# A change to a kernel

A Trainium2 kernel in Tile. Each change is traced through the code before it is run; then its result is given, and at the end why.

## The inputs

From the reference program:

~~~python
kernel_name = 'mk_gnn_preln_d2_gnn_r8_20d13c'
~~~

The reference program's inputs, by name, type and shape:

~~~text
x: float32 [1250, 512]
src: int32 [20000]
dst: int32 [20000]
L0_gnn_norm1_g: float32 [512]
L0_gnn_norm1_b: float32 [512]
L0_gnn_norm2_g: float32 [512]
L0_gnn_norm2_b: float32 [512]
L0_gnn_W_conv: float32 [512, 512]
L0_gnn_b_conv: float32 [512]
L0_gnn_Wq: float32 [512, 512]
L0_gnn_Wk: float32 [512, 512]
L0_gnn_Wv: float32 [512, 512]
L0_gnn_Wo: float32 [512, 512]
L0_gnn_proj: float32 [256, 64]
L1_gnn_eps: float32 []
L1_gnn_W1: float32 [512, 1024]
L1_gnn_b1: float32 [1024]
L1_gnn_g1: float32 [1024]
L1_gnn_be1: float32 [1024]
L1_gnn_W2: float32 [1024, 512]
L1_gnn_b2: float32 [512]
L1_gnn_g2: float32 [512]
L1_gnn_be2: float32 [512]
~~~

## The kernel

This version passes the check below. Parts that the changes do not touch are left out, as marked.

~~~python
import itertools
from contextlib import ExitStack
from types import SimpleNamespace
import concourse.bass as bass
import concourse.tile as tile
from concourse import bass_isa, mybir
from concourse.bass import ds
from concourse.masks import make_identity
from concourse._compat import with_exitstack
F32 = mybir.dt.float32
F16 = mybir.dt.float16
F32R = mybir.dt.float32r
I32 = mybir.dt.int32
I16 = mybir.dt.int16
AF = mybir.ActivationFunctionType
ALU = mybir.AluOpType
AX = mybir.AxisListType
PSUM = bass.MemoryType.PSUM
N, D, E = 1250, 512, 20000
HID = 2 * D
KD = D // 128
KH = HID // 128
TOK = 256
HEADS, DH, M = 8, 64, 256
NSPLIT = [(0, 417), (417, 417), (834, 416)]
ESPLIT = [(0, 418), (418, 416), (834, 416)]
BSPLIT = [(0, 512), (512, 512), (1024, 226)]
EPS = 1e-5
KEPS = 1e-6
S = 128
NJ = -(-N // S)
ROWS = [min(S, N - j * S) for j in range(NJ)]
NT = TOK // 128
TG = 10
NGR = N // TG
# ... lines 36 to 42 stand in the diff
TB = 50
BG = TB // TG
HN = 626
NH = HN // 2
P = 125
NB = N // P
NG, NC = 20, 8
W = 128
NW = -(-N // W)
NP = N + W
@with_exitstack
def sorted_graph(ctx: ExitStack, tc: tile.TileContext, ed, x, n1g, n1b, n2g, n2b, wconv, bconv,
                 wq, wk, wv, wo, proj, eps, w1, b1, g1, be1, w2, b2, g2, be2, out):
    nc = tc.nc
    const = ctx.enter_context(tc.tile_pool(name="const", bufs=1))
    nat = ctx.enter_context(tc.tile_pool(name="nat", bufs=1))
    tmp = ctx.enter_context(tc.tile_pool(name="tmp", bufs=2))
    ident, epsc = ed.ident, ed.epsc
    order = tc.keep_in_program_order
    def weight(w, name, pool, tag, **kw):
        k, n = w.shape[0] // 128, w.shape[1]
        t = pool.tile([128, k, n], F32, name=name, tag=tag, **kw)
        nc.sync.dma_start(t, w.rearrange("(k p) n -> p k n", p=128))
        return t
    def layernorm_relu(s, groups, d, done):
        mv = tmp.tile([S, NJ, 2], F32, name="ln_mv")
        rs = tmp.tile([S, NJ], F32, name="ln_rs")
        nb = tmp.tile([S, NJ], F32, name="ln_nb")
        nc.gpsimd.memset(mv, 1.0)
        for js in groups:
            for j in js:
                st = tmp.tile([S, 6], F32, name="ln_st")
                nc.vector.bn_stats(st[:ROWS[j]], s[:ROWS[j], j, :])
                nc.vector.bn_aggr(mv[:ROWS[j], j, :], st[:ROWS[j]])
            g = slice(js[0], js[-1] + 1)
            nc.scalar.activation(rs[:, g], mv[:, g, 1], AF.Sqrt, bias=epsc, scale=1.0)
            nc.vector.reciprocal(rs[:, g], rs[:, g])
            nc.vector.scalar_tensor_tensor(nb[:, g], mv[:, g, 0], -1.0, rs[:, g], op0=ALU.mult, op1=ALU.mult)
            for j in js:
                n = ROWS[j]
                t = d(j)
                nc.scalar.activation(t[:n], s[:n, j, :], AF.Relu, bias=nb[:n, j:j + 1], scale=rs[:n, j:j + 1])
                done(j, t)
    def halves(hi, lo, t):
        nc.scalar.copy(hi, t)
        nc.vector.tensor_tensor(lo, t, hi.bitcast(F32), ALU.subtract)
    def keep_up(n, ps):
        for _ in range(n):
            nc.tensor.matmul(ps, ed.zeros[:, :128], ed.zeros, start=True, stop=True)
    def quarters(t):
        k, n = t.shape[1] // 2, t.shape[2] // 2
        return {(i, j): t[:, j * k:(j + 1) * k, i * n:(i + 1) * n] for i in range(2) for j in range(2)}
    def affine(sb, st, g, b, shift=None):
        mv = tmp.tile([128, 2], F32, name="mv")
        r = tmp.tile([128, 2], F32, name="r")
        nc.vector.bn_aggr(mv, st.rearrange("p i s -> p (i s)"))
        nc.scalar.activation(r[:, 0:1], mv[:, 1:2], AF.Sqrt, bias=epsc, scale=1.0)
        if shift is not None:
            nc.vector.tensor_tensor(mv[:, 0:1], mv[:, 0:1], shift, ALU.add)
        nc.vector.reciprocal(r[:, 0:1], r[:, 0:1])
        nc.vector.tensor_tensor(r[:, 1:2], r[:, 0:1], negT[:, g:g + 1], ALU.mult)
        nc.vector.tensor_tensor(sb[:, 0:1], r[:, 0:1], vT[:, g:g + 1], ALU.mult)
        nc.vector.scalar_tensor_tensor(sb[:, 1:2], mv[:, 0:1], r[:, 1:2], vT[:, b:b + 1], op0=ALU.mult, op1=ALU.add)
    hT = nat.tile([128, KD, N], F32, name="hT", tag="T")
    wide = ctx.enter_context(ExitStack())
    adjp = wide.enter_context(tc.tile_pool(name="adj", bufs=1, side="right"))
    adj = adjp.tile([S, NJ, N], F32R, name="adj")
    hip = wide.enter_context(tc.tile_pool(name="hi", bufs=1, side="right"))
    x1 = hip.tile([S, NJ, D], F32, name="x1", tag="hi")
    att = wide.enter_context(ExitStack())
    ap1 = att.enter_context(tc.tile_pool(name="att", bufs=1))
    ap2 = att.enter_context(tc.tile_pool(name="att2", bufs=2))
    mm = att.enter_context(tc.tile_pool(name="mm", bufs=4, space=PSUM))
    sc = att.enter_context(tc.tile_pool(name="scores", bufs=1, space=PSUM))
    build = ExitStack()
    edge = build.enter_context(tc.tile_pool(name="edge", bufs=1, side="right"))
    ohp = build.enter_context(tc.tile_pool(name="onehot", bufs=2, side="right"))
    accp = build.enter_context(tc.tile_pool(name="acc", bufs=2, space=PSUM))
    def load_x(t, js):
        for j in js:
# ... lines 123 to 126 left out
    load_x(x1, range(NT, NJ))
    wvt = weight(wv, "v", ap2, "w", bufs=1)
    vectors = dict(n1g=n1g, n1b=n1b, n2g=n2g, n2b=n2b, bconv=bconv, b1=b1, g1=g1, be1=be1, b2=b2, g2=g2, be2=be2)
    rows = sum(v.shape[0] // 128 for v in vectors.values())
# ... lines 131 to 134 left out
    for name, v in vectors.items():
        k = v.shape[0] // 128
# ... lines 137 to 145 left out
    va = ap1.tile([128, NT, HEADS, DH + 1], F32, name="va")
    nc.gpsimd.memset(va, 1.0)
    prow, kcol = (t.rearrange("p (b q) i -> p b q i", q=BG) for t in (ed.prow, ed.kcol))
    def onehots(bt, parts=(BG,)):
        op = ohp.tile([128, BG, S, 2], F16, name="op")
        ok = ohp.tile([128, BG, NJ * TG, 2], F16, name="ok")
        q = 0
        for n in parts:
            qs = slice(q, q + n)
            for t, keys, iota in ((op, prow, ed.iop), (ok, kcol, ed.iok)):
                shape = [128, n, iota.shape[1], 2]
                i = nc.vector.tensor_tensor(t[:, qs], iota.unsqueeze(1).to_broadcast(shape),
                                            keys[:, bt, qs].unsqueeze(2).to_broadcast(shape), ALU.is_equal)
# ... lines 159 to 162 left out
    def count(bt, op, ok):
        acc = accp.tile([S, NJ, TB], F32, name="acc")
        for q in range(BG):
            for i in range(2):
                nc.tensor.matmul(acc[:, :, q * TG:(q + 1) * TG], op[:, q, :, i],
                                 ok[:, q, :, i].rearrange("p (j t) -> p j t", t=TG),
                                 start=(q == 0 and i == 0), stop=(q == BG - 1 and i == 1), skip_group_check=True)
        nc.scalar.copy(adj[:, :, bt * TB:(bt + 1) * TB], acc)
    def transposed(j, t):
# ... lines 172 to 175 left out
        nc.scalar.copy(hT[:, :, j * S:j * S + n], ps[:, :, :n])
    def nodes(js):
        layernorm_relu(x1, [js], lambda j: tmp.tile([S, D], F32, name="hn", tag="row"), transposed)
    def first_nodes():
        for j in range(NT):
            transposed(j, ed.x0[:, j, :])
    def features(wt, name):
        tT = ap1.tile([128, KD, TOK], F32, name=f"{name}T", tag="tT")
        dg = ap1.tile([128, NT, HEADS], F32, name=f"{name}_dg")
        pd = mm.tile([HEADS, TOK], F32, name="mm")
        for b in range(KD):
# ... lines 187 to 192 left out
            nc.scalar.activation(tT[:, b, :], ps, AF.Copy, scale=DH ** -0.25)
            sq = ap2.tile([128, TOK], F32, name="sq")
            nc.scalar.activation(sq, tT[:, b, :], AF.Square)
# ... lines 196 to 198 left out
        nc.scalar.copy(d8, pd)
        yield
        ps = mm.tile([128, NT, HEADS], F32, name="mm")
        for t in range(NT):
# ... lines 203 to 212 left out
    kf = ap1.tile([128, NT, HEADS, M], F32, name="kf")
    kmx = ap1.tile([128, NT, HEADS], F32, name="kmx")
    pairs = [(t, b) for t in range(NT) for b in range(KD)]
# ... lines 216 to 219 left out
    def normed(j, engine):
        n = ROWS[j]
        xn = ap2.tile([128, KD, S], F32, name="xn")
        for f in range(KD):
            src, gain, shift = hT[:, f, j * S:j * S + n], gc[:, 0, f:f + 1], gc[:, 1, f:f + 1]
            if engine is nc.scalar:
                nc.scalar.activation(xn[:, f, :n], src, AF.Identity, bias=shift, scale=gain)
# ... lines 227 to 229 left out
    def beside():
# ... lines 231 to 234 left out
        nc.scalar.copy(projT, ps)
        yield
        more = iter(range(NT, NJ))
        def node():
            for j in more:
                nodes([j])
                break
        keys = features(ed.wk, "k")
        try:
            while True:
                next(keys)
# ... lines 246 to 249 left out
        wqt = ed.wk
# ... lines 251 to 253 left out
        nc.scalar.copy(vT, ps)
# ... lines 255 to 260 left out
        for n, (t, b) in enumerate(pairs):
            ps = scores(kT, t, b)
            o = 2 * b
            nc.scalar.copy(kf[:, t, o:o + 2, :], ps)
# ... lines 265 to 268 left out
            if b == KD - 1:
                nc.scalar.copy(va[:, t, :, :DH], pv.rearrange("p (h d) -> p h d", d=DH))
# ... lines 271 to 287 left out
        nc.scalar.activation(gc[:, 0, :], gmv[:, :, 1], AF.Sqrt, bias=epsc, scale=1.0)
# ... lines 289 to 291 left out
        nc.tensor.matmul(kmall, km8.to_broadcast([HEADS, 128]), ident[:HEADS, :HEADS], start=True, stop=True)
        kb = ap1.tile([128, NT, HEADS], F32, name="kb")
        for t in range(NT):
            nc.vector.scalar_tensor_tensor(kb[:, t, :], kmall, -1.0, kdg[:, t, :], op0=ALU.mult, op1=ALU.subtract)
# ... lines 296 to 298 left out
        nc.vector.tensor_tensor(gc[:, 1, :], col["n1b"], gc[:, 1, :], ALU.subtract)
        yield
        todo = iter([(t, o) for t in range(NT) for o in range(HEADS)])
        def exponentials(n):
            for t, o in itertools.islice(todo, n):
                nc.scalar.activation(kf[:, t, o, :], kf[:, t, o, :], AF.Exp, bias=kb[:, t, o:o + 1], scale=1.0)
# ... lines 305 to 315 left out
        exponentials(NT * HEADS)
    qT = []
    rest = beside()
    rest = beside()
    nbt = N // TB
    ahead = onehots(0, (2, 3))
    next(rest)
    for bt in range(nbt):
        oh, ahead = ahead, onehots(bt + 1, (BG,) if bt else (2, 3)) if bt + 1 < nbt else None
        count(bt, *oh)
        if bt % 4 != 3:
            next(rest, None)
    for _ in rest:
# ... lines 329 to 332 left out
    hi = hip.tile([S, NJ, D], F32R, name="hi", tag="hi")
    lo = lop.tile([S, NJ, D], F32R, name="lo", tag="lo")
# ... lines 335 to 354 left out
    ao = ap1.tile([128, NT, HEADS, DH], F32, name="ao")
    qfs, qfTs = {}, {}
    def keyvalue(mb, q4):
        ps = mm.tile([128, 4, DH + 1], F32, name="mm")
        for i in range(4):
            hd = 4 * q4 + i
            for t in range(NT):
                nc.tensor.matmul(ps[:, i, :], kf[:, t, hd, mb * 128:(mb + 1) * 128], va[:, t, hd, :],
                                 start=(t == 0), stop=(t == NT - 1))
        nc.vector.tensor_copy(kv[:, mb, 4 * q4:4 * q4 + 4, :], ps)
    qT, qdg = qT
    def query(n):
# ... lines 367 to 371 left out
        nc.vector.scalar_tensor_tensor(qb, qb, -1.0, qdg[:, t, o:o + 2], op0=ALU.mult, op1=ALU.subtract)
        qf = qfs[n] = ap2.tile([128, 2, M], F32, name="qf")
        for i in range(2):
            nc.scalar.activation(qf[:, i, :], ps[:, i, :], AF.Exp, bias=qb[:, i:i + 1], scale=1.0)
        nc.vector.tensor_scalar(qf, qf, M ** -0.5, KEPS, op0=ALU.mult, op1=ALU.add)
    def turn(n):
# ... lines 378 to 382 left out
        nc.scalar.copy(qfTs[n], pT)
# ... lines 384 to 398 left out
    for i in range(len(pairs) + 2):
# ... lines 400 to 406 left out
        for j in range(2 * i + 1, min(2 * i + 3, NJ)):
# ... lines 408 to 415 left out
    for f in range(KD):
        ps = mm.tile([128, TOK], F32, name="mm")
        for t in range(NT):
            nc.tensor.transpose(ps[:, t * 128:(t + 1) * 128],
                                ao[:, t, 2 * f:2 * f + 2, :].rearrange("p h d -> p (h d)"), ident)
        nc.scalar.copy(aT[:, f, :], ps)
    for b in range(KD):
# ... lines 423 to 426 left out
        bias = col["bconv"][:, b:b + 1]
        nc.scalar.activation(end, ps[:, TOK - 1:], AF.Identity, bias=bias, scale=1.0)
        nc.vector.scalar_tensor_tensor(hT[:, b, :TOK], hT[:, b, :TOK], bias, ps, op0=ALU.add, op1=ALU.add)
        nc.scalar.activation(hT[:, b, TOK:], hT[:, b, TOK:], AF.Identity, bias=end, scale=1.0)
# ... lines 431 to 435 left out
    xs = p2.tile([S, NJ, D], F32, name="xs")
    load_x(xs, range(NJ))
    def add_rows(f):
        fs = slice(f * 128, (f + 1) * 128)
        for j0 in range(0, NJ, 4):
            js = range(j0, min(j0 + 4, NJ))
# ... lines 442 to 451 left out
    st2 = p2.tile([S, NJ, 3, 6], F32, name="st2")
# ... lines 453 to 457 left out
    for f in range(KD):
        fs = slice(f * 128, (f + 1) * 128)
        st = tmp.tile([128, 3, 6], F32, name="st")
        for i, (n0, n) in enumerate(BSPLIT if f == KD - 1 else ESPLIT):
            c = slice(n0, n0 + n)
            ps = banks.pop(0)[:, :n] if banks else mm.tile([128, n], F32, name="mm")
            for part in (hi, lo):
                if part is lo and i == 1 and f > 0:
                    add_rows(f - 1)
                for j, k in enumerate(ROWS):
                    nc.tensor.matmul(ps, part[:k, j, fs], adj[:k, j, c],
                                     start=(part is hi and j == 0), stop=(part is lo and j == NJ - 1))
# ... lines 470 to 476 left out
            if f == KD - 1 and i == 0:
                early(range(6, NJ))
# ... lines 479 to 482 left out
        if f < KD - 1:
            nc.scalar.activation(hT[:, f, :], hT[:, f, :], AF.Identity, bias=sb[:, 1:2], scale=sb[:, 0:1])
    for n0, n in ((0, 128), (128, 384), (1024, 226)):
        nc.scalar.activation(hT[:, f, n0:n0 + n], hT[:, f, n0:n0 + n], AF.Identity, bias=sb[:, 1:2], scale=sb[:, 0:1])
# ... lines 487 to 493 left out
    s1 = ed.x0
    nc.gpsimd.tensor_tensor(s1, left1[1, 0], left1[1, 1], ALU.add)
    nc.gpsimd.tensor_tensor(left1[1, 0], left1[0, 0], left1[1, 0], ALU.subtract)
    h2 = p2.tile([S, NJ, D], F32, name="h2", tag="h2")
    hi = hip.tile([S, NJ, D], F32R, name="hi", tag="hi")
    lo = lop.tile([S, NJ, D], F32R, name="lo", tag="lo")
    zT = nat.tile([128, KD, 2 * HN], F32, name="zT", tag="T")
    nc.gpsimd.memset(zT[:, :, N:], 0.0)
    mv = tmp.tile([S, NJ, 2], F32, name="ln_mv")
    rs = tmp.tile([S, NJ], F32, name="ln_rs")
    nb = tmp.tile([S, NJ], F32, name="ln_nb")
# ... lines 505 to 509 left out
    for g in groups:
# ... lines 511 to 515 left out
        if g[0] == 0 or g[-1] == NJ - 1:
# ... lines 517 to 524 left out
    def root(g):
        w = slice(g[0], g[-1] + 1)
        nc.scalar.activation(rs[:, w], mv[:, w, 1], AF.Sqrt, bias=epsc, scale=1.0)
    def lows(j):
        n = ROWS[j]
        order(nc.vector.tensor_tensor(lo[:n, j, :], h2[:n, j, :], hi[:n, j, :].bitcast(F32), ALU.subtract))
    def quick(j, meanwhile):
        d = tmp.tile([S, D], F32, name="d", tag="row")
        order(nc.vector.tensor_scalar(d, xs[:, j, :], mv[:, j, 0:1], 0.0, op0=ALU.subtract, op1=ALU.max))
        order(nc.vector.reciprocal(rs[:, j:j + 1], rs[:, j:j + 1]))
        order(nc.vector.tensor_scalar(hi[:, j, :], d, rs[:, j:j + 1], None, op0=ALU.mult))
        nc.scalar.activation(h2[:, j, :], d, AF.Copy, scale=rs[:, j:j + 1])
        meanwhile()
    def first():
# ... lines 539 to 550 left out
    quick(0, first)
    quick(1, second)
    for g, after in zip(groups[2:], groups[3:] + ((),)):
        w = slice(g[0], g[-1] + 1)
        order(nc.vector.reciprocal(rs[:, w], rs[:, w]))
        order(nc.vector.scalar_tensor_tensor(nb[:, w], mv[:, w, 0], -1.0, rs[:, w], op0=ALU.mult, op1=ALU.mult))
        for j in g:
            n = ROWS[j]
            for t in (hi, h2):
                nc.scalar.activation(t[:n, j, :], xs[:n, j, :], AF.Relu, bias=nb[:n, j:j + 1], scale=rs[:n, j:j + 1])
# ... lines 561 to 567 left out
    def turn_rows(t, ps):
# ... lines 569 to 574 left out
        nc.scalar.copy(zT[:, :, t * S:t * S + n], ps[:, :, :n])
    def add_sources(t, j, ps, parts):
        n, k = ROWS[t], ROWS[j]
        for part in parts:
            nc.tensor.matmul(ps[:n], adj[:k, j, t * S:t * S + n], part[:k, j, :],
                             start=(part is hi and j == 0), stop=(part is lo and j == NJ - 1))
    gate = tmp.tile([128, 1], F32, name="gate")
    sums = {t: mm.tile([S, D], F32, name="mm") for t in range(6)}
    for j in range(NJ):
# ... lines 584 to 586 left out
    for t in range(6, NJ):
        sums[t] = mm.tile([S, D], F32, name="mm")
        for j in range(NJ):
# ... lines 590 to 594 left out
        for j in range(3 * (t - 6), min(3 * (t - 6) + 3, NJ)):
            n = ROWS[j]
            order(nc.gpsimd.tensor_tensor(xs[:n, j, :], xs[:n, j, :], h2[:n, j, :], ALU.add))
    late = [(t, sums[t]) for t in range(NJ - 2, NJ)]
# ... lines 599 to 605 left out
    def sums_right(engine, r, t1, t2, t3):
        add(engine, t3, r[1, 1], r[1, 0], ALU.subtract)
        add(engine, t2, t3, r[0, 0], ALU.add)
        add(engine, t1, r[1, 0], r[0, 0], ALU.subtract)
    class Dense:
# ... lines 611 to 615 left out
        def multiply(self, p, ks=None, halves=(0, 1)):
            left, right = self.ops[p]
            n = left.shape[1]
            banks, m = self.B if p in (2, 3, 5) else self.A, self.m
            for i in halves:
                for k in range(n) if ks is None else ks:
# ... lines 622 to 629 left out
        def keep(self, p, i):
            t = self.kept[p] = p4.tile([128, 2, NH], F32, name="kept", bufs=4)
            for c in range(2):
                nc.scalar.activation(t[:, c, :], self.A[c], AF.Identity, bias=self.part(i, 0, c)[1], scale=1.0)
# ... lines 634 to 642 left out
        def after(self, p, direct=False):
# ... lines 644 to 654 left out
            elif p == 4:
                for c in range(2):
                    o, b, st, _ = self.part(1, 0, c)
                    nc.scalar.activation(o, self.A[c], AF.Identity, bias=b, scale=1.0)
# ... lines 659 to 672 left out
    add(nc.gpsimd, s2, s1, left1[0, 0], ALU.subtract)
    add(nc.gpsimd, s4, left1[0, 1], s2, ALU.subtract)
# ... lines 675 to 679 left out
    def relu(d, i):
        f, sb = d.norm(i, "g1", "be1")
        nc.scalar.activation(hid[:, f, :], hid[:, f, :], AF.Relu, bias=sb[:, 1:2], scale=sb[:, 0:1])
    sw = None
    later = []
    for m0 in (0, 2):
        d = {c: Dense(ops1, m, KH // 2, hid, "b1") for c, m in zip("ab", (m0, m0 + 1))}
        for p, c in ((1, "a"), (2, "a"), (1, "b"), (2, "b"), (6, "a"), (6, "b"), (5, "a"), (5, "b"), (7, "a"), (7, "b"),
# ... lines 688 to 690 left out
            if late and p == 2:
# ... lines 692 to 694 left out
                add(nc.vector, tz[:, 2], r[0, 1], tz[:, 0], ALU.subtract)
            if p == 4:
                relu(d[c], 1)
            if m0 and (p, c) == (4, "b"):
                sw = p4.tile([128, 3, KH // 2, D // 2], F32, name="sw", tag="tz")
                add(nc.vector, sw[:, 0], left2[1, 0], left2[1, 1], ALU.add)
                add(nc.vector, sw[:, 1], sw[:, 0], left2[0, 0], ALU.subtract)
# ... lines 702 to 709 left out
    add(nc.vector, left2[1, 0], left2[0, 0], left2[1, 0], ALU.subtract)
    add(nc.vector, sw[:, 2], left2[0, 1], sw[:, 1], ALU.subtract)
    def apply(o, sb):
        for i, (n0, n) in enumerate(BSPLIT):
            c = o[:, n0:n0 + n]
            if i == 1:
                nc.scalar.activation(c, c, AF.Identity, bias=sb[:, 1:2], scale=sb[:, 0:1])
# ... lines 717 to 747 left out
    for ks in (ready, [KH // 2 - 1]):
        for d in (a, b):
            for p in (1, 2):
                d.multiply(p, ks)
            if ks != ready:
                d.after(1)
                d.after(2)
    for k in range(KH // 2):
        add(nc.vector, rh[0, 1][:, k, :], rh[0, 1][:, k, :], th[:, 0, k, :], ALU.subtract)
# ... lines 757 to 766 left out
    b.after(4, direct=True)
# ... lines 768 to 777 left out
def any_graph(ctx: ExitStack, tc: tile.TileContext, ed, x, src, dst, n1g, n1b, n2g, n2b, wconv, bconv,
             wq, wk, wv, wo, proj, eps, w1, b1, g1, be1, w2, b2, g2, be2, out):
    nc = tc.nc
    const = ctx.enter_context(tc.tile_pool(name="const", bufs=1))
    nat = ctx.enter_context(tc.tile_pool(name="nat", bufs=1))
    tmp = ctx.enter_context(tc.tile_pool(name="tmp", bufs=2))
# ... lines 784 to 786 left out
    ones = const.tile([128, 128], F32)
    nc.vector.memset(ones, 1.0)
    epsc = const.tile([128, 1], F32)
    nc.vector.memset(epsc, EPS)
    def row(v, name, pool=const):
        t = pool.tile([P, v.shape[0]], F32, name=name)
        nc.sync.dma_start(t, bass.AP(tensor=v.tensor, offset=v.offset, ap=[[0, P], [1, v.shape[0]]]))
        return t
    def weight(w, name, pool, tag):
        k, n = w.shape[0] // 128, w.shape[1]
# ... lines 797 to 799 left out
    def shared(w):
        nc.sync.dma_start(ed.wk, w.rearrange("(k p) n -> p k n", p=128))
        return ed.wk
    def layernorm_relu(s, d):
        st = tmp.tile([P, NB, 6], F32, name="ln_st")
        mv = tmp.tile([P, NB, 2], F32, name="ln_mv")
        rs = tmp.tile([P, NB], F32, name="ln_rs")
        for j in range(NB):
            nc.vector.bn_stats(st[:, j, :], s[:, j, :])
            nc.vector.bn_aggr(mv[:, j, :], st[:, j, :])
            nc.scalar.activation(rs[:, j:j + 1], mv[:, j, 1:2], AF.Sqrt, bias=epsc[:P], scale=1.0)
            nc.vector.reciprocal(rs[:, j:j + 1], rs[:, j:j + 1])
            nc.vector.tensor_scalar(d[:, j, :], s[:, j, :], mv[:, j, 0:1], rs[:, j:j + 1],
                                    op0=ALU.subtract, op1=ALU.mult)
            nc.scalar.activation(d[:, j, :], d[:, j, :], AF.Relu)
    def batchnorm_stats(t, g, in_place):
        mu = stat.tile([P, D], F32, name="stat")
        for j in range(NB):
            nc.tensor.matmul(mu, ones[:P, :P], t[:, j, :], start=(j == 0), stop=(j == NB - 1))
        nc.scalar.activation(mu, mu, AF.Copy, scale=1.0 / N)
        s = stat.tile([P, D], F32, name="stat")
        for j in range(NB):
            c = t[:, j, :] if in_place else tmp.tile([P, D], F32, name="c", tag="row")
            nc.vector.tensor_tensor(c, t[:, j, :], mu, ALU.subtract)
            sq = tmp.tile([P, D], F32, name="sq")
            nc.scalar.activation(sq, c, AF.Square)
            nc.tensor.matmul(s, ones[:P, :P], sq, start=(j == 0), stop=(j == NB - 1))
        sd = tmp.tile([P, D], F32, name="bn_sd", bufs=1)
        nc.scalar.activation(sd, s, AF.Sqrt, bias=epsc[:P], scale=1.0 / N)
# ... lines 829 to 839 left out
    edge = p1.enter_context(tc.tile_pool(name="edge", bufs=1))
    ohp = p1.enter_context(tc.tile_pool(name="onehot", bufs=3))
    mm = p1.enter_context(tc.tile_pool(name="mm", bufs=3, space=PSUM))
    iot = edge.tile([P, N], F16, name="iot")
    ends = edge.tile([P, 2, NG, NC], F32, name="ends")
    table = edge.tile([P, NW, NG, 2, NC], F16, name="table")
    base = edge.tile([1, NW * NG], I32, name="base")
    last = edge.tile([1, 1], I32, name="last")
    with tc.tile_pool(name="prep", bufs=1) as prep:
        raw = []
        for v, name in ((dst, "dst"), (src, "src")):
            t = prep.tile([NG, NC * P], I32, name=f"{name}_i")
            nc.sync.dma_start(t, v.rearrange("(g e) -> g e", g=NG))
            raw.append(t)
        for j in range(NB):
            nc.sync.dma_start(xs[:, j, :], x[j * P:(j + 1) * P, :])
        nc.gpsimd.iota(iot, pattern=[[1, N]], base=0, channel_multiplier=0,
                       allow_small_or_imprecise_dtypes=True)
        woff = prep.tile([P, NW, NG], F32, name="woff")
        nc.gpsimd.iota(woff, pattern=[[W, NW], [0, NG]], base=0, channel_multiplier=0,
# ... lines 860 to 862 left out
        for t, name in zip(raw, ("dst", "src")):
# ... lines 864 to 879 left out
        nc.tensor.matmul(ps, ones[:NG, :P], diag, start=True, stop=True)
# ... lines 881 to 883 left out
        nc.vector.tensor_tensor(win, woff, lim[:, 0:1, :].to_broadcast([P, NW, NG]), ALU.add)
        nc.vector.tensor_scalar(win, win, float(N), None, op0=ALU.min)
        nc.vector.tensor_copy(base, win[0:1].rearrange("p w g -> p (w g)"))
        nc.vector.tensor_copy(ends[:, 0], cols[1])
        for w in range(NW):
            nc.vector.tensor_tensor(table[:, w, :, 1, :], cols[0],
                                    win[:, w, :].unsqueeze(2).to_broadcast([P, NG, NC]), ALU.subtract)
# ... lines 891 to 893 left out
        nc.vector.tensor_tensor(span, lim[0:1, 1, :], lim[0:1, 0, :], ALU.subtract)
        widest = prep.tile([1, 1], F32, name="widest")
        nc.vector.tensor_reduce(widest, span, AX.X, ALU.max)
        extra = prep.tile([1, 1], I32, name="extra")
        nc.vector.tensor_copy(extra, widest)
        nc.vector.tensor_scalar(extra, extra, W.bit_length() - 1, None, op0=ALU.logical_shift_right)
        nc.vector.tensor_scalar(last, extra, float(NG), float(NG), op0=ALU.mult, op1=ALU.add)
    def count_edges(accp, s, d, b):
        acc = accp.tile([P, 12 * W], F32, name="acc")
        for k in range(NC):
            oh = ohp.tile([P, N + W], F16, name="oh")
            nc.vector.tensor_scalar(oh[:, :N], iot, s[:, k:k + 1], None, op0=ALU.is_equal)
            nc.vector.tensor_scalar(oh[:, N:], iot[:, :W], d[:, k:k + 1], None, op0=ALU.is_equal)
            for j in range(NB):
                nc.tensor.matmul(acc[:, j * W:(j + 1) * W], oh[:, j * P:(j + 1) * P], oh[:, N:],
# ... lines 909 to 911 left out
        nc.vector.tensor_tensor(a, acc[:, :NB * W].rearrange("p (j w) -> p j w", w=W), a, ALU.add)
    layernorm_relu(xs, h)
    with tc.tile_pool(name="acc", bufs=1, space=PSUM) as accp:
        for g in range(NG):
            b = nc.vector.value_load(base[0:1, g:g + 1], min_val=0, max_val=N)
# ... lines 917 to 922 left out
    NT = TOK // 128
    hT = ap1.tile([128, KD, TOK], F32, name="hT")
    for f in range(KD):
# ... lines 926 to 929 left out
        nc.scalar.copy(hT[:, f, :], ps)
# ... lines 931 to 937 left out
    nc.scalar.copy(projT, ps)
# ... lines 939 to 944 left out
    def features(w, name):
        wt = shared(w)
        tT = ap1.tile([128, KD, TOK], F32, name=f"{name}T", tag="tT")
        dg = ap1.tile([128, NT, HEADS], F32, name=f"{name}_dg")
        for b in range(KD):
# ... lines 950 to 953 left out
            nc.scalar.activation(tT[:, b, :], ps, AF.Copy, scale=DH ** -0.25)
        ps = mm.tile([128, NT, KD, 2], F32, name="mm")
        for b in range(KD):
            sq = ap2.tile([128, TOK], F32, name="sq")
            nc.scalar.activation(sq, tT[:, b, :], AF.Square)
            for t in range(NT):
                nc.tensor.matmul(ps[:, t, b, :], sq[:, t * 128:(t + 1) * 128], half, start=True, stop=True)
        for t in range(NT):
# ... lines 962 to 970 left out
    kdg, kscores = features(wk, "k")
    kf = ap1.tile([128, NT, HEADS, M], F32, name="kf")
    kmx = ap1.tile([128, NT, HEADS], F32, name="kmx")
    for t in range(NT):
        for a in range(2):
            for bb in range(2):
                ps = kscores(t, a, bb)
                o = a * KD + 2 * bb
                nc.scalar.copy(kf[:, t, o:o + 2, :], ps)
# ... lines 980 to 984 left out
    kb = ap1.tile([128, NT, HEADS], F32, name="kb")
    for t in range(NT):
        nc.vector.scalar_tensor_tensor(kb[:, t, :], kmall, -1.0, kdg[:, t, :], op0=ALU.mult, op1=ALU.subtract)
        for o in range(HEADS):
            nc.scalar.activation(kf[:, t, o, :], kf[:, t, o, :], AF.Exp, bias=kb[:, t, o:o + 1], scale=1.0)
        nc.vector.tensor_scalar(kf[:, t], kf[:, t], M ** -0.5, KEPS, op0=ALU.mult, op1=ALU.add)
    wt = shared(wv)
    va = ap1.tile([128, NT, HEADS, DH + 1], F32, name="va")
    nc.gpsimd.memset(va, 1.0)
    for t in range(NT):
# ... lines 995 to 998 left out
        nc.scalar.copy(va[:, t, :, :DH], ps.rearrange("p (h d) -> p h d", d=DH))
    kv = ap1.tile([128, 2, HEADS, DH + 1], F32, name="kv")
    for mb in range(2):
        for q4 in range(2):
            ps = mm.tile([128, 4, DH + 1], F32, name="mm")
            for i in range(4):
                hd = 4 * q4 + i
                for t in range(NT):
                    nc.tensor.matmul(ps[:, i, :], kf[:, t, at(hd), mb * 128:(mb + 1) * 128], va[:, t, hd, :],
                                     start=(t == 0), stop=(t == NT - 1))
            nc.vector.tensor_copy(kv[:, mb, 4 * q4:4 * q4 + 4, :], ps)
    qdg, qscores = features(wq, "q")
    ao = ap1.tile([128, NT, HEADS, DH], F32, name="ao")
    for t in range(NT):
        for a in range(2):
            for bb in range(2):
# ... lines 1015 to 1018 left out
                nc.vector.scalar_tensor_tensor(qb, qb, -1.0, qdg[:, t, o:o + 2], op0=ALU.mult, op1=ALU.subtract)
                qf = ap2.tile([128, 2, M], F32, name="qf")
                for i in range(2):
                    nc.scalar.activation(qf[:, i, :], ps[:, i, :], AF.Exp, bias=qb[:, i:i + 1], scale=1.0)
# ... lines 1023 to 1028 left out
                nc.scalar.copy(qT, pT)
# ... lines 1030 to 1042 left out
    LAST = TOK - 1
    aT = ap1.tile([128, KD, LAST + P], F32, name="aT")
    for f in range(KD):
        ps = mm.tile([128, TOK], F32, name="mm")
        for t in range(NT):
            nc.tensor.transpose(ps[:, t * 128:(t + 1) * 128],
                                ao[:, t, 2 * f:2 * f + 2, :].rearrange("p h d -> p (h d)"), ident)
        nc.scalar.copy(aT[:, f, :TOK], ps)
        nc.vector.tensor_copy(aT[:, f, TOK:], aT[:, f, LAST:TOK].to_broadcast([128, P - 1]))
    mixed = -(-TOK // P)
    for j in range(mixed + 1):
        c = j * P if j < mixed else LAST
# ... lines 1055 to 1057 left out
        nc.scalar.copy(ha[:, j, :], ps)
# ... lines 1059 to 1061 left out
    with tc.tile_pool(name="acc2", bufs=1, space=PSUM) as accp, tc.For_i(NG, todo, 1) as i:
        e = edge.tile([P, 1, 2, NC], F32, name="e")
        nc.vector.tensor_copy(e, pairs[:, ds(i, 1)])
        b = nc.vector.value_load(base[0:1, ds(i, 1)], min_val=0, max_val=N)
# ... lines 1066 to 1075 left out
    for j in range(NB):
        nc.vector.tensor_tensor(xn[:, j, :], h[:, j, :], mu, ALU.subtract)
# ... lines 1078 to 1085 left out
    for n0, n in NSPLIT:
        ps = mm.tile([128, n], F32, name="mm")
        nc.tensor.matmul(ps, ones[:P, :], deg[:, n0:n0 + n], start=True, stop=True)
# ... lines 1089 to 1099 left out
    gather(xn, lambda ps, f, c: nc.vector.tensor_tensor(agg[:, f, c], ps, rdeg[:, c], ALU.mult))
    for j in range(NB):
        ps = mm.tile([P, D], F32, name="mm")
        for f in range(KD):
            nc.tensor.matmul(ps, agg[:, f, j * P:(j + 1) * P], wct[:, f, :], start=(f == 0), stop=(f == KD - 1))
        t = tmp.tile([P, D], F32, name="t", tag="row")
        nc.vector.tensor_tensor(t, ps, bcr, ALU.add)
        nc.vector.scalar_tensor_tensor(h[:, j, :], t, 0.0, h[:, j, :], op0=ALU.max, op1=ALU.add)
    mu, gain = batchnorm_stats(h, g2r, in_place=True)
    for j in range(NB):
        nc.vector.tensor_tensor(h[:, j, :], h[:, j, :], gain, ALU.mult)
        nc.gpsimd.tensor_tensor(xs[:, j, :], xs[:, j, :], h[:, j, :], ALU.add)
    conv.close()
    e1 = tmp.tile([P, 1], F32, name="e1")
    nc.sync.dma_start(e1, bass.AP(tensor=eps.tensor, offset=eps.offset, ap=[[0, P], [1, 1]]))
    nc.vector.tensor_scalar(e1, e1, 1.0, None, op0=ALU.add)
    for j in range(NB):
        a = adj[:, j, j * P:(j + 1) * P]
        nc.vector.scalar_tensor_tensor(a, ident[:P, :P], e1, a, op0=ALU.mult, op1=ALU.add)
    h2 = p2.tile([P, NB, D], F32, name="h2", tag="nat")
    layernorm_relu(xs, h2)
    zT = p2.tile([128, KD, N], F32, name="zT", tag="trT")
    gather(h2, lambda ps, f, c: nc.scalar.copy(zT[:, f, c], ps))
    for j in range(NB):
        nc.gpsimd.tensor_tensor(xs[:, j, :], xs[:, j, :], h2[:, j, :], ALU.add)
    wide.close()
    p3 = ctx.enter_context(tc.tile_pool(name="p3", bufs=1))
    w2t = weight(w2, "w2", p3, "w2")
    b2r, g2r, e2r = row(b2, "b2v", p3), row(g2, "g2v", p3), row(be2, "e2v", p3)
    vec = p3.tile([3 * KH, 128], F32, name="vec")
    for i, v in enumerate((b1, g1, be1)):
        nc.sync.dma_start(vec[i * KH:(i + 1) * KH, :], v.rearrange("(m p) -> m p", p=128))
    ps = mm.tile([128, 3 * KH], F32, name="mm")
    nc.tensor.transpose(ps, vec, ident[:3 * KH, :3 * KH])
    vT = p3.tile([128, 3, KH], F32, name="vT")
    nc.vector.tensor_copy(vT, ps.rearrange("p (i m) -> p i m", i=3))
    hid = p3.tile([128, KH, N], F32, name="hid")
    for m in range(KH):
        st = tmp.tile([128, len(NSPLIT), 6], F32, name="st")
        for i, (n0, n) in enumerate(NSPLIT):
            ps = mm.tile([128, n], F32, name="mm")
            for k in range(KD):
                nc.tensor.matmul(ps, w1t[:, k, m * 128:(m + 1) * 128], zT[:, k, n0:n0 + n],
                                 start=(k == 0), stop=(k == KD - 1))
            nc.scalar.activation(hid[:, m, n0:n0 + n], ps, AF.Identity, bias=vT[:, 0, m:m + 1], scale=1.0)
            nc.vector.bn_stats(st[:, i, :], hid[:, m, n0:n0 + n])
        mv = tmp.tile([128, 2], F32, name="mv")
        nc.vector.bn_aggr(mv, st.rearrange("p i s -> p (i s)"))
        s = tmp.tile([128, 1], F32, name="s")
        nc.scalar.activation(s, mv[:, 1:2], AF.Sqrt, bias=epsc, scale=1.0)
        nc.vector.reciprocal(s, s)
        nc.vector.tensor_tensor(s, s, vT[:, 1, m:m + 1], ALU.mult)
        nc.vector.tensor_scalar(hid[:, m, :], hid[:, m, :], mv[:, 0:1], s, op0=ALU.subtract, op1=ALU.mult)
        nc.scalar.activation(hid[:, m, :], hid[:, m, :], AF.Relu, bias=vT[:, 2, m:m + 1], scale=1.0)
    o = p2.tile([P, NB, D], F32, name="o", tag="nat")
    for j in range(NB):
        ps = mm.tile([P, D], F32, name="mm")
        for m in range(KH):
            nc.tensor.matmul(ps, hid[:, m, j * P:(j + 1) * P], w2t[:, m, :], start=(m == 0), stop=(m == KH - 1))
        nc.vector.tensor_tensor(o[:, j, :], ps, b2r, ALU.add)
    mu, gain = batchnorm_stats(o, g2r, in_place=True)
    for j in range(NB):
        nc.vector.tensor_tensor(o[:, j, :], o[:, j, :], gain, ALU.mult)
        nc.gpsimd.tensor_tensor(o[:, j, :], o[:, j, :], e2r, ALU.add)
        nc.vector.scalar_tensor_tensor(xs[:, j, :], o[:, j, :], 0.0, xs[:, j, :], op0=ALU.max, op1=ALU.add)
        nc.sync.dma_start(out[j * P:(j + 1) * P, :], xs[:, j, :])
@with_exitstack
def tile_gnn(ctx: ExitStack, tc: tile.TileContext, x, src, dst, *rest):
    nc = tc.nc
    pre = ctx.enter_context(tc.tile_pool(name="pre", bufs=1))
    ed = SimpleNamespace()
    order = tc.keep_in_program_order
    ed.ident = pre.tile([128, 128], F32, name="ident")
    ed.iop = pre.tile([128, S, 2], F16, name="iop")
    ed.iok = pre.tile([128, NJ * TG, 2], I16, name="iok")
    ed.prow = pre.tile([128, NGR, 2], F16, name="prow")
    ed.kcol = pre.tile([128, NGR, 2], I16, name="kcol")
    ed.x0 = pre.tile([S, NT, D], F32, name="x0")
    ed.wk = pre.tile([128, KD, D], F32, name="wk")
    ed.epsc = pre.tile([128, 1], F32, name="epsc")
# ... lines 1180 to 1217 stand in the diff
        order(nc.vector.memset(ed.zeros, 0.0))
        idle = rawp.tile([128, 512], F32, name="idle")
        def keep_up(n):
            for _ in range(n):
                order(nc.tensor.matmul(idle, ed.zeros[:, :128], ed.zeros, start=True, stop=True))
# ... lines 1223 to 1277 stand in the diff
        order(nc.vector.bn_aggr(mv, st))
        order(nc.scalar.activation(rs[:, 1:2], mv[:, 1:2], AF.Sqrt, bias=ed.epsc, scale=1.0))
        for j in range(NT):
            r = rs[:, j:j + 1]
            order(nc.vector.reciprocal(r, r))
            if j:
                order(nc.vector.scalar_tensor_tensor(nb[:, 1:2], mv[:, 0:1], -1.0, r, op0=ALU.mult, op1=ALU.mult))
# ... lines 1285 to 1293 stand in the diff
    with arms.Else():
        any_graph(tc, ed, x, src, dst, *rest)
_INS = ['x', 'src', 'dst', 'L0_gnn_norm1_g', 'L0_gnn_norm1_b', 'L0_gnn_norm2_g', 'L0_gnn_norm2_b',
        'L0_gnn_W_conv', 'L0_gnn_b_conv', 'L0_gnn_Wq', 'L0_gnn_Wk', 'L0_gnn_Wv', 'L0_gnn_Wo', 'L0_gnn_proj',
        'L1_gnn_eps', 'L1_gnn_W1', 'L1_gnn_b1', 'L1_gnn_g1', 'L1_gnn_be1', 'L1_gnn_W2', 'L1_gnn_b2',
        'L1_gnn_g2', 'L1_gnn_be2']
_OUTS = [((N, D), 'float32')]
def kernel(**inputs):
    import numpy as _np
    import concourse.bacc as _bacc
    import concourse.tile as _tile
    from concourse import mybir as _mybir
    from concourse.bass_utils import run_bass_kernel_spmd as _run
    nc = _bacc.Bacc("TRN2", target_bir_lowering=False, num_devices=1)
    arrays, args = {}, []
    for name in _INS:
        a = _np.ascontiguousarray(inputs[name])
        arrays[f"in_{name}_dram"] = a
        args.append(nc.dram_tensor(f"in_{name}_dram", a.shape, _mybir.dt.from_np(a.dtype), kind="ExternalInput").ap())
    for i, (shape, dtype) in enumerate(_OUTS):
        dt = _mybir.dt.from_np(_np.dtype(dtype))
        args.append(nc.dram_tensor(f"out_{i}_dram", shape, dt, kind="ExternalOutput").ap())
    with _tile.TileContext(nc) as tc:
        tile_gnn(tc, *args)
    r = _run(nc, [arrays], core_ids=[0])
    got = tuple(r.results[0][f"out_{i}_dram"] for i in range(len(_OUTS)))
    return got[0]
~~~

## The check

Each version is built for the chip and then run in the instruction-level simulator with its race detector on. The run must end, and the outputs must be finite and agree with the reference within bounds. A version can fail by a data race, a semaphore race, a deadlock, NaN or inf, wrong values, a read of memory that it has not written, or a refusal by the build. The simulator fills memory that was never written with NaN and refuses most reads of bytes that still belong to an earlier tile. Tile gives a tile its slot at its first write; tiles of one tag take their slots in the order in which the code first writes them, while other ready work may be reordered; a deadlock over slots is found when the kernel is built.

## Change 1, to the kernel above

~~~diff
--- before.py
+++ after.py
@@ -36,7 +36,8 @@
 SLOT = 256
 STEP = 16
 RB = 10
-KP = E // (STEP * RB) - 1
+KS = E // (STEP * RB)
+KP = KS - 1
 SPAN = STEP * (RB - 1) + SLOT
 LAST = (E - SLOT) // STEP
 JK = 1280
@@ -1180,38 +1181,40 @@
     ed.zeros = pre.tile([128, 512], F16, name="zeros")
     bad = pre.tile([1, 1], I32, name="bad")
     with tc.tile_pool(name="raw", bufs=1) as raw, tc.tile_pool(name="rawp", bufs=1, space=PSUM) as rawp:
-        kd, ks = (raw.tile([KP, SPAN], I32, name=name) for name in ("kd", "ks"))
+        kd, ks = (raw.tile([KS, SPAN], I32, name=name) for name in ("kd", "ks"))
         few = E - (KP - 1) * STEP * RB
         def edges(queue, t, v, p0, p1, c0, c1):
             at = bass.AP(tensor=v.tensor, offset=v.offset + p0 * STEP * RB + c0, ap=[[STEP * RB, p1 - p0], [1, c1 - c0]])
             order(queue.dma_start(t[p0:p1, c0:c1], at))
         edges(nc.sync, kd, dst, 0, 96, 0, SPAN)
         edges(nc.scalar, kd, dst, 96, KP, 0, few)
-        order(nc.vector.memset(kd[96:, few:], 0))
-        order(nc.vector.memset(ks[96:, few:], 0))
+        order(nc.vector.memset(kd[96:KP, few:], 0))
+        order(nc.vector.memset(ks[96:KP, few:], 0))
+        edges(nc.scalar, kd, dst, KP, KS, 0, STEP * RB)
         edges(nc.scalar, kd, dst, 96, KP - 1, few, SPAN)
         edges(nc.sync, ks, src, 0, 96, 0, SPAN)
         edges(nc.sync, ks, src, 96, KP, 0, few)
         edges(nc.sync, ks, src, 96, KP - 1, few, SPAN)
         for j in range(NT):
             order(nc.sync.dma_start(ed.x0[:, j, :], x[j * S:(j + 1) * S, :]))
-        wk = rest[6]
+        wk = rest[7]
         order(nc.sync.dma_start(ed.wk, wk.rearrange("(k p) n -> p k n", p=128)))
         def iota(t, pattern, step=0, base=0):
             order(nc.gpsimd.iota(t, pattern=pattern, base=base, channel_multiplier=step,
                                  allow_small_or_imprecise_dtypes=True))
-        first = raw.tile([KP, NGR + 1, RB], F16, name="first")
-        iota(first, [[TG, NGR + 1], [0, RB]])
-        ones, more = (raw.tile([KP, 128], F16, name=name) for name in ("ones", "more"))
-        order(nc.gpsimd.memset(ones, 1.0))
-        order(nc.gpsimd.affine_select(out=more, in_=ones, pattern=[[0, 128]], compare_op=ALU.is_ge,
-                                      fill=float(E // STEP - KP * RB), base=KP - 2, channel_multiplier=-1))
-        start = raw.tile([KP, RB, NGR], F16, name="start")
-        iota(start, [[1, RB], [0, NGR]], step=RB)
+        ones = raw.tile([KS, 128], F16, name="ones")
+        one = raw.tile([KP, 1], F32, name="one")
+        zero = raw.tile([S, 1], F32, name="zero")
+        first = raw.tile([KS, NGR + 1], F16, name="first")
+        iota(first, [[TG, NGR + 1]])
+        for t, v in ((ones, 1.0), (one, 1.0), (zero, 0.0)):
+            order(nc.gpsimd.memset(t, v))
+        start = raw.tile([KP, RB, 2], F16, name="start")
+        iota(start, [[1, RB], [0, 2]], step=RB)
+        iota(ed.iok, [[JK, NJ], [1, TG], [0, 2]])
+        iota(ed.iop, [[1, S], [0, 2]])
         lead = raw.tile([128, NGR], F32, name="lead")
         iota(lead, [[TG, NGR]])
-        iota(ed.iop, [[1, S], [0, 2]])
-        iota(ed.iok, [[JK, NJ], [1, TG], [0, 2]])
         order(nc.gpsimd.memset(ed.ident, 0.0))
         make_identity(nc, ed.ident, nomemset=True)
         order(nc.vector.memset(ed.epsc, EPS))
@@ -1223,55 +1226,58 @@
         keep_up(6)
         root = raw.tile([128, 1], F32, name="root")
         order(nc.scalar.activation(root, ed.epsc, AF.Sqrt))
-        sample = raw.tile([KP, RB], F16, name="sample")
-        order(nc.vector.tensor_copy(sample, kd[:, STEP - 1:STEP * RB:STEP]))
-        less = raw.tile([KP, NGR + 1, RB], F16, name="less")
-        order(nc.vector.tensor_tensor(less, sample.unsqueeze(1).to_broadcast([KP, NGR + 1, RB]), first, ALU.is_lt))
+        def compared(t, x, y, op):
+            k, n = t.shape[0], t.shape[2] // 2
+            shape = [k, RB, n, 2]
+            order(nc.vector.tensor_tensor(t.rearrange("p b (n i) -> p b n i", i=2),
+                                          x.unsqueeze(2).to_broadcast(shape),
+                                          y.rearrange("p (n i) -> p n i", i=2).unsqueeze(1).to_broadcast(shape), op))
+        sample = raw.tile([KS, RB, 2], F16, name="sample")
+        order(nc.vector.tensor_copy(sample, kd[:, STEP - 1:STEP * RB:STEP].unsqueeze(2).to_broadcast([KS, RB, 2])))
+        less = raw.tile([KS, RB, NGR + 1], F16, name="less")
+        compared(less, sample, first, ALU.is_lt)
         cnt = rawp.tile([128, NGR + 1], F32, name="cnt")
         for b in range(RB):
-            order(nc.tensor.matmul(cnt, more if b == RB - 1 else ones, less[:, :, b],
-                                   start=(b == 0), stop=(b == RB - 1)))
+            order(nc.tensor.matmul(cnt, ones, less[:, b, :], start=(b == 0), stop=(b == RB - 1)))
         kd16, pk, jk = (raw.tile([KP, SPAN], F16, name=name) for name in ("kd16", "pk", "jk"))
-        order(nc.scalar.copy(kd16, kd))
+        order(nc.scalar.copy(kd16, kd[:KP]))
         out = raw.tile([KP, few - 1], F16, name="out")
         wrong = raw.tile([KP, 1], F32, name="wrong")
         order(nc.vector.tensor_tensor(out, kd16[:, :few - 1], kd16[:, 1:few], ALU.is_gt))
+        pi, ji = (raw.tile([KP, SPAN], I32, name=name) for name in ("pi", "ji"))
+        order(nc.vector.tensor_scalar(pi, ks[:KP], S - 1, None, op0=ALU.bitwise_and))
+        order(nc.scalar.copy(pk, pi))
+        begin = raw.tile([KP, NGR + 1], F16, name="begin")
+        order(nc.vector.tensor_scalar(begin, cnt[:KP], float(LAST), None, op0=ALU.min))
+        pick = raw.tile([KP, RB, NGR + 1], F16, name="pick")
+        compared(pick, start, begin, ALU.is_equal)
+        order(nc.vector.tensor_scalar(ji, ks[:KP], 7, None, op0=ALU.logical_shift_right))
         order(nc.vector.tensor_reduce(wrong, out, AX.X, ALU.max))
         wps = rawp.tile([1, 1], F32, name="wps")
-        one = raw.tile([KP, 1], F32, name="one")
-        order(nc.gpsimd.memset(one, 1.0))
-        order(nc.tensor.matmul(wps, wrong, one, start=True, stop=True))
         keep_up(4)
-        pi, ji = (raw.tile([KP, SPAN], I32, name=name) for name in ("pi", "ji"))
-        order(nc.vector.tensor_scalar(pi, ks, S - 1, None, op0=ALU.bitwise_and))
-        order(nc.scalar.copy(pk, pi))
-        begin = raw.tile([KP, NGR], F16, name="begin")
-        order(nc.vector.tensor_scalar(begin, cnt[:KP, :NGR], float(LAST), None, op0=ALU.min))
-        pick = raw.tile([KP, RB, NGR], F16, name="pick")
-        order(nc.vector.tensor_tensor(pick, begin.unsqueeze(1).to_broadcast([KP, RB, NGR]), start, ALU.is_equal))
-        order(nc.vector.tensor_scalar(ji, ks, 7, None, op0=ALU.logical_shift_right))
-        order(nc.scalar.activation(jk, ji, AF.Copy, scale=float(JK)))
         keys = rawp.tile([128, 2, 2, NGR], F32, name="keys")
         parts = ((kd16, 0), (pk, 1), (jk, 0))
         for i, (t, kind) in enumerate(parts):
             for h in range(2):
                 for b in range(RB):
                     c = STEP * b + 128 * h
-                    order(nc.tensor.matmul(keys[:, kind, h, :], t[:, c:c + 128], pick[:, b, :],
+                    order(nc.tensor.matmul(keys[:, kind, h, :], t[:, c:c + 128], pick[:, b, :NGR],
                                            start=(i == h == b == 0), stop=(t is jk and h == 1 and b == RB - 1),
                                            skip_group_check=True))
+            if i == 0:
+                order(nc.tensor.matmul(wps, wrong, one, start=True, stop=True))
         far = raw.tile([1, NGR], F32, name="far")
         most = raw.tile([1, 1], F32, name="most")
-        order(nc.vector.tensor_tensor(far, cnt[0:1, 1:], begin[0:1, :], ALU.subtract))
+        order(nc.vector.tensor_tensor(far, cnt[0:1, 1:], begin[0:1, :NGR], ALU.subtract))
         order(nc.vector.tensor_reduce(most, far, AX.X, ALU.max))
         order(nc.vector.scalar_tensor_tensor(bad, most, SLOT // STEP - 0.5, wps, op0=ALU.is_ge, op1=ALU.max))
         junk = raw.tile([S, D], F32, name="junk")
         acc, rs, nb = (raw.tile([S, NT], F32, name=name) for name in ("acc", "rs", "nb"))
         st = raw.tile([S, 6], F32, name="st")
         mv = raw.tile([S, 2], F32, name="mv")
-        zero = raw.tile([S, 1], F32, name="zero")
-        order(nc.gpsimd.memset(zero, 0.0))
         for func, bias, scale, i in ((AF.Identity, zero, -1.0 / D, 0), (AF.Square, acc[:, 0:1], 1.0, 1)):
+            if i:
+                order(nc.scalar.activation(jk, ji, AF.Copy, scale=float(JK)))
             order(nc.scalar.activation(junk, ed.x0[:, 0, :], func, bias=bias, scale=scale, accum_out=acc[:, i:i + 1]))
         order(nc.scalar.activation(rs[:, 0:1], acc[:, 1:2], AF.Sqrt, bias=ed.epsc, scale=1.0 / D))
         order(nc.vector.bn_stats(st, ed.x0[:, 1, :]))
@@ -1285,9 +1291,9 @@
             else:
                 order(nc.vector.tensor_tensor(nb[:, 0:1], acc[:, 0:1], r, ALU.mult))
             order(nc.scalar.activation(ed.x0[:, j, :], ed.x0[:, j, :], AF.Relu, bias=nb[:, j:j + 1], scale=r))
-        order(nc.scalar.copy(ed.prow, keys[:, 1].rearrange("p h g -> p g h")))
         order(nc.vector.tensor_tensor(ed.kcol, keys[:, 0].rearrange("p h g -> p g h"),
                                       lead.unsqueeze(2).to_broadcast([128, NGR, 2]), ALU.subtract))
+        order(nc.vector.tensor_copy(ed.prow, keys[:, 1].rearrange("p h g -> p g h")))
     v = nc.values_load(bad[0:1, 0:1], min_val=0, max_val=KP)
     with tc.If(v == 0) as arms:
         sorted_graph(tc, ed, x, *rest)
~~~

### Trace

1. The diff in order.
 - `KS = E // (STEP * RB)` = 125, `KP` = 124 as before.
 - `kd`, `ks` grow to 125 partitions. The memsets are cut to `96:KP`, and one DMA fills row 124 of `kd`.
 - `wk` moves from `rest[6]` to `rest[7]`.
 - `first`, `start`, `ones` are reshaped, `more` goes, `one` and `zero` are set early, and the `iok`/`iop` iotas move.
 - `compared` replaces two compares. `sample`, `less`, `begin`, `pick` take new shapes, and `cnt` is summed with `ones` only.
 - `pi`, `pk`, `begin`, `pick`, `ji` move ahead of the `wrong` reduction. The `wps` matmul moves into the keys loop after `i == 0`.
 - The write of `jk` leaves its place ahead of the keys loop and goes into the `for func` loop.
 - The `ed.prow` copy goes from scalar to vector, after `ed.kcol`.

2. Rows and columns of `kd`. `SPAN` = 16·9+256 = 400, and `few` = 20000−123·160 = 320. Row 95 covers edges 15200..15600. Row 123 with 320 columns ends at 19680+320 = 20000. Row 122 with 400 columns ends at 19920. The new row 124 starts at 19840 and takes 160 columns, ending at 20000. No DMA leaves the input.

3. Does anything read the unwritten part of row 124? `kd[124, 160:]` and all of `ks[124]` have no writer. `sample` reads `kd[:, STEP - 1:STEP * RB:STEP]`, columns 15, 31, ..., 159, all inside the new DMA. The other readers are `kd[:KP]` and `ks[:KP]` (twice). In rows 96..123 columns 320..399 come from the memset, with rows 96..122 overwritten by DMA. Every byte these reads touch has a writer.

4. Is `rest[7]` the key weight? After `x, src, dst` the list runs n1g 0, n1b 1, n2g 2, n2b 3, W_conv 4, b_conv 5, Wq 6, Wk 7. `features(ed.wk, "k")` wants Wk, so the index now names the right tensor. Its shape is unchanged for the DMA.

5. `compared` by hand. For `less` [125,10,126], n = 63 and the shape is [125,10,63,2]. `sample` [125,10,2] is broadcast along axis 2, and `first` [125,126] becomes [125,1,63,2] and is broadcast along axis 1. For `pick` [124,10,126], `start` [124,10,2] and `begin` [124,126] fit the same way. All operands are F16 in SBUF at partition 0, with three free dimensions as in `onehots`. Integers reach 1250, below 2048, so F16 holds them exactly. The operands fit.

6. `cnt`. The lhsT `ones` is [125,128] and the rhs `less[:, b, :]` is [125,126], ten matmuls, start at b=0 and stop at b=9, 504 bytes per partition, within one bank. The full sum counts 1250 samples. `begin` is `min(cnt, 1234)`, since `LAST` = 19744//16 = 1234. At begin 1234, `pick` hits p=123, b=4, columns 64..319, inside the written data.

7. Does the bound on `far` still hold? For the last group cnt[125] = 1250 and begin[124] ≤ 1234, so far ≥ 16, and the test is `is_ge` 15.5. Formerly the weight 10 on row 123's last sample gave 1239+10 = 1249 and at least 15. Now `bad` becomes 1 on valid inputs and the `Else` arm runs. That arm is written for any graph and reloads its weights through `shared`. This alone is a change of route, not evidently of result.

8. `wps` inside the keys loop. It has its own PSUM tile, while `keys` is 2·2·125·4 = 2000 bytes in another bank. The Trainium skill's PSUM page says `first_mm` clears bits only in the bank that holds the output, so the open `keys` group keeps its partial sums. `wrong` is reduced before the loop, and `one` is memset with `ones` and `zero`. The move is sound.

9. Now `jk`. It is created by `kd16, pk, jk = (raw.tile([KP, SPAN], F16, name=name) ...)`, which writes nothing. The line `order(nc.scalar.activation(jk, ji, AF.Copy, scale=float(JK)))` used to stand before `keys`. Its only printed write now stands under `if i:` in `for func, bias, scale, i in (...)`. Which comes first, that write or a read?

10. The reader is `parts = ((kd16, 0), (pk, 1), (jk, 0))`. Trip i=0 reads `kd16`, written by `nc.scalar.copy(kd16, kd[:KP])`. Trip i=1 reads `pk`, written from `pi`. Trip i=2, h=0, b=0 issues `nc.tensor.matmul(keys[:, 0, 0, :], jk[:, 0:128], pick[:, 0, :NGR])`; the last trip, h=1, b=9, reads `jk[:, 272:400]`. All 20 matmuls are emitted before `far`, `most`, `bad`, `junk` and the `for func` loop, whose second trip holds the first write of `jk`.

11. Can scheduling put the write ahead? Dependencies follow the order in which the instructions are written: a read and then a write of the same tile gives a write-after-read edge, so the activation must wait for the matmuls, not the reverse. `order` pins program order and does not turn the edge round. The lines between the two places are all visible in the diff, and none writes `jk`. The pool has `bufs=1` and `jk` is a single tile, so no previous generation supplies data. The matmuls read a tile with no earlier writer, and its slot is only given at that later write. This holds on every schedule.

12. The remaining places. `ed.prow` by `vector.tensor_copy` reads PSUM `keys` into F16 SBUF, legal for that engine. `zero` and `one` are written before use. `raw` shrinks: `first` from 2520 to 252 bytes, `start` from 2500 to 40, `more` gone, so space is no concern.

13. Weighing. The route change of step 7 does not by itself produce a wrong output. The `jk` read before its only write is certain and comes before any output is formed, since `keys` is made ahead of the branch. The forecast is a read of memory that was never written. A refusal at build over the unplaced tile, or NaN from the same bytes, would be the same fault under another name and ranks behind.

Verdict before the run: it reads memory that it has not written, or goes out of bounds (chance of passing: 4 in 100).

### Result

The version read memory that it had not written, or went out of bounds.

~~~text
RuntimeError: Attempt to read data for sbuf tensor jk_134 (id: 29) accessed memory that's uninitialized
~~~

## Trying a fix

Steps 9 to 11 found it: the message's tensor `jk_134` is the tile `jk`, read by the `keys` matmuls before its only printed write. The repair restores that write ahead of the loop, after `ji`; the other parts, `kd16` and `pk`, already have earlier writers.

~~~diff
--- before.py
+++ after.py
@@ -1256,4 +1256,5 @@
         wps = rawp.tile([1, 1], F32, name="wps")
         keep_up(4)
+        order(nc.scalar.activation(jk, ji, AF.Copy, scale=float(JK)))
         keys = rawp.tile([128, 2, 2, NGR], F32, name="keys")
         parts = ((kd16, 0), (pk, 1), (jk, 0))
@@ -1277,6 +1278,4 @@
         mv = raw.tile([S, 2], F32, name="mv")
         for func, bias, scale, i in ((AF.Identity, zero, -1.0 / D, 0), (AF.Square, acc[:, 0:1], 1.0, 1)):
-            if i:
-                order(nc.scalar.activation(jk, ji, AF.Copy, scale=float(JK)))
             order(nc.scalar.activation(junk, ed.x0[:, 0, :], func, bias=bias, scale=scale, accum_out=acc[:, i:i + 1]))
         order(nc.scalar.activation(rs[:, 0:1], acc[:, 1:2], AF.Sqrt, bias=ed.epsc, scale=1.0 / D))
~~~

Every part now has its writer before its matmuls, and `ji` is written before `jk`, so no ordering cycle appears and no space is added. The remaining risk is step 7: a last `far` of 16 against 15.5 may send sorted inputs to `any_graph`, an arm written for any graph. A value error hidden by the first fault is possible, but a pass is more likely. Chance of passing: 86 in 100.

The patched version passed the check.

The run confirms that `jk` now has a writer before the `keys` matmuls and that the outputs agree; the patched version was not run on a chip. The patch cures the fault by putting the write ahead of the reads. It gives up one part of the change, the place of the `jk` write between the two activations into `junk`. The pass does not show which arm ran, so step 7's bound on `far` remains a place to look at. If `any_graph` ran, as the `far` arithmetic says, the agreeing outputs do not test the values that `jk` gives to `ed.kcol`.

## Why change 1 failed

The deciding rule is in the code and the stated check: a read traced before a tile's first write has no producer, and the later write can only wait for the read. Before the change the write stood just ahead of `keys = rawp.tile(...)`, which protected these lines.

On a chip (not run) the matmuls would multiply stale bytes into `keys` and so into `ed.kcol`, a real error for `sorted_graph`. Whether the output suffers is unclear: by the `far` arithmetic `bad` becomes 1, and the printed lines of `any_graph` do not use `ed.kcol`.

The trace in hindsight. The forecast before the first run was right, by the real cause. Steps 9 to 11 decided it, and they hold.

Recounting agrees: row 124 ends at 20000; `begin` at 1234 gives columns 64..319; the last `jk` slice is 272..400; `keys` takes 2000 bytes. The result settles that the build accepted the unplaced tile, which step 13 had left open.

Step 7 also recounts: 1250 − 1234 = 16, above 15.5, against 1249 − 1234 = 15 before. The repair leaves those lines alone, so the patched version has this too. Its pass shows that the output is within the bounds of the check, not which arm ran.

To carry over. When a change moves a tile's only write to another place in the program, list every read of that tile by loop trip and check that the write is still traced ahead of the first one, since `order` does not turn a later write into a producer.
